# A change to a kernel

A Trainium2 kernel in Tile. Each change is traced through the code before it is run; then its result is given, and at the end why.

## The inputs

From the reference program:

~~~python
kernel_name = 'mk_flamingo_gated_d4_seqx_r4_a2a067'
~~~

The reference program's inputs, by name, type and shape:

~~~text
x: float32 [16, 128, 256]
ctx_1024: float32 [16, 128, 256]
fside_Bx1xSxS2_0: float32 [16, 1, 128, 128]
mask_BxSxS2_bk0: bool [16, 128, 128]
mask_BxS2_bk0: bool [16, 128]
g_xattn: float32 [4]
g_ffn: float32 [4]
L0_xattn_Wq: float32 [256, 256]
L0_xattn_bq: float32 [256]
L0_xattn_Wk: float32 [256, 256]
L0_xattn_bk: float32 [256]
L0_xattn_Wv: float32 [256, 256]
L0_xattn_bv: float32 [256]
L0_xattn_Wo: float32 [256, 256]
L0_xattn_bo: float32 [256]
L0_ffn_router_w: float32 [8, 256]
L0_ffn_gate_w: float32 [8, 704, 256]
L0_ffn_up_w: float32 [8, 704, 256]
L0_ffn_down_w: float32 [8, 256, 704]
L1_xattn_Wq: float32 [256, 256]
L1_xattn_bq: float32 [256]
L1_xattn_Wk: float32 [256, 256]
L1_xattn_bk: float32 [256]
L1_xattn_Wv: float32 [256, 256]
L1_xattn_bv: float32 [256]
L1_xattn_Wout: float32 [256, 256]
L1_xattn_bout: float32 [256]
L1_ffn_gate_w: float32 [8, 256]
L1_ffn_gate_bias: float32 [8]
L1_ffn_w1: float32 [8, 512, 256]
L1_ffn_w2: float32 [8, 256, 512]
L1_ffn_w3: float32 [8, 512, 256]
L1_ffn_sw1: float32 [512, 256]
L1_ffn_sw2: float32 [256, 512]
L1_ffn_sw3: float32 [512, 256]
L2_xattn_Wq: float32 [256, 256]
L2_xattn_bq: float32 [256]
L2_xattn_Wk: float32 [256, 256]
L2_xattn_bk: float32 [256]
L2_xattn_Wv: float32 [256, 256]
L2_xattn_bv: float32 [256]
L2_xattn_Wo: float32 [256, 256]
L2_xattn_bo: float32 [256]
L2_ffn_phi_w: float32 [2048, 256]
L2_ffn_phi_b: float32 [2048]
L2_ffn_expert_w: float32 [64, 256, 256]
L2_ffn_expert_b: float32 [64, 256]
L3_xattn_W_Q: float32 [256, 1024]
L3_xattn_W_K: float32 [256, 1024]
L3_xattn_W_V: float32 [256, 1024]
L3_xattn_W_O: float32 [1024, 256]
L3_ffn_Wq: float32 [256, 512]
L3_ffn_bq: float32 [512]
L3_ffn_bn_gamma: float32 [64]
L3_ffn_bn_beta: float32 [64]
L3_ffn_sub_key0: float32 [32, 32]
L3_ffn_sub_key1: float32 [32, 32]
L3_ffn_expert_down: float32 [256, 256]
L3_ffn_expert_up: float32 [256, 256]
~~~

## The kernel

This version passes the check below. Parts that the changes do not touch are left out, as marked.

~~~python
from contextlib import ExitStack
import numpy as np
import concourse.bacc as bacc
import concourse.bass as bass
import concourse.tile as tile
from concourse import mybir
from concourse._compat import with_exitstack
from concourse.bass_utils import run_bass_kernel_spmd
from concourse.masks import make_identity
F32 = mybir.dt.float32
I32 = mybir.dt.int32
BF16 = mybir.dt.bfloat16
AF = mybir.ActivationFunctionType
ALU = mybir.AluOpType
AX = mybir.AxisListType
P = 128
B, S, D = 16, 128, 256
NH = 16
NG, GT = 4, 512
ENGINES = {mybir.EngineType.PE, mybir.EngineType.Activation, mybir.EngineType.DVE, mybir.EngineType.Pool}
HUGE = 2.0 ** 100
SENT = -1.0e30
FOUND = 1.0e30
# ... lines 24 to 29 stand in the diff
    const = ctx.enter_context(tc.tile_pool(name="const", bufs=1))
    resid = ctx.enter_context(tc.tile_pool(name="resid", bufs=1))
    xtp = ctx.enter_context(tc.tile_pool(name="xtp", bufs=4))
    wp = ctx.enter_context(tc.tile_pool(name="wp", bufs=4))
    small = ctx.enter_context(tc.tile_pool(name="small", bufs=6))
    row = ctx.enter_context(tc.tile_pool(name="row", bufs=4))
    psum = ctx.enter_context(tc.tile_pool(name="psum", bufs=8, space=bass.MemoryType.PSUM))
    def bank(name):
        return psum.tile([P, 512], F32, tag="ps", name=name)
    def broadcast(ap, n):
        return ap.rearrange("(o n) -> o n", o=1).to_broadcast([P, n])
    xb = [resid.tile([P, D], F32, tag=f"x{b}", name=f"x{b}") for b in range(B)]
    def load_x(b):
        nc.sync.dma_start(out=xb[b], in_=a["x"][b])
    for b in range(2):
        load_x(b)
    gates = const.tile([P, 8], F32, name="gates")
    nc.sync.dma_start(out=gates[:, 0:4], in_=broadcast(a["g_xattn"], 4))
    nc.sync.dma_start(out=gates[:, 4:8], in_=broadcast(a["g_ffn"], 4))
    nc.scalar.activation(gates, gates, AF.Tanh)
    def gate_x(layer):
        return gates[:, layer : layer + 1]
    def gate_f(layer):
        return gates[:, 4 + layer : 5 + layer]
    ident = const.tile([P, P], F32, name="ident")
    make_identity(nc, ident)
    nhalf = const.tile([P, 1], F32, name="nhalf")
    nc.gpsimd.memset(nhalf, -0.5)
    ones = const.tile([P, P], F32, name="ones")
    nc.gpsimd.memset(ones, 1.0)
    before = const.tile([P, P], F32, name="before")
    nc.gpsimd.affine_select(
        out=before, in_=ones, compare_op=ALU.is_gt, fill=0.0, base=0, pattern=[[1, P]], channel_multiplier=-1
    )
    def counting(n, step, name):
        i = const.tile([P, n], I32, name=f"{name}i")
        nc.gpsimd.iota(i, pattern=[[step, n]], base=0, channel_multiplier=0)
        f = const.tile([P, n], F32, name=name)
        nc.vector.tensor_copy(f, i)
        return f
    count = counting(P, 1, "count")
    steps = counting(16, P, "steps")
    tiles = counting(2 * B, P, "tiles")
    parti = const.tile([P, 1], I32, name="parti")
    nc.gpsimd.iota(parti, pattern=[[0, 1]], base=0, channel_multiplier=1)
    part = const.tile([P, 1], F32, name="part")
    nc.vector.tensor_copy(part, parti)
    pari = const.tile([P, 1], I32, name="pari")
    nc.vector.tensor_scalar(pari, parti, 4, 1, ALU.arith_shift_right, ALU.bitwise_and)
    parity = const.tile([P, 2], F32, name="parity")
    nc.vector.tensor_copy(parity[:, 1:2], pari)
    nc.vector.tensor_scalar(parity[:, 0:1], parity[:, 1:2], -1.0, 1.0, ALU.mult, ALU.add)
    part1 = const.tile([P, 1], F32, name="part1")
    nc.vector.tensor_scalar(part1, part, 1.0, None, ALU.add)
    sparei = const.tile([P, NBLK1], I32, name="sparei")
    nc.gpsimd.iota(sparei, pattern=[[P, NBLK1]], base=2 * B * S + 1, channel_multiplier=1)
    spare = const.tile([P, NBLK1], F32, name="spare")
    nc.vector.tensor_copy(spare, sparei)
    normed = [tc.dram_tile([B * S, D], F32, name=f"normed{i}") for i in range(2)]
    spill = tc.dram_tile([B, P, 2048], F32, name="spill")
    results = [tc.dram_tile([(2 * B + n) * S, D], F32, name=f"results{i}") for i, n in enumerate((NBLK0, NBLK1))]
    def load_slot(src, cols, name, queue=nc.sync):
        t = wp.tile([P, WSLOT], F32, tag="w", name=name)
        queue.dma_start(out=t[:, 0:cols], in_=src)
        return t
    aw = {}
    def load_attention(layer):
        t = wp.tile([P, WSLOT], F32, tag="w", name=f"aw{layer}")
        src = a[f"aw{layer}"]
        nc.sync.dma_start(out=t[:, 0:2560], in_=src[:, 0:2560])
        nc.sync.dma_start(out=t[:, 3340:3596], in_=broadcast(a[f"bv{layer}"], D))
        tgbo = t[:, 3072:3328]
        nc.sync.dma_start(out=tgbo, in_=broadcast(a[f"bo{layer}"], D))
        wo = t[:, 2560:3072].rearrange("p (c m) -> p c m", c=2)
        bqk = t[:, 3328:3332].rearrange("p (n c) -> p n c", n=2)
        for i in range(2):
            for j in range(4):
                r = slice(64 * i + 16 * j, 64 * i + 16 * (j + 1))
                part = src[32 * j : 32 * j + 16, :]
                nc.sync.dma_start(
# ... lines 110 to 119 left out
        nc.vector.tensor_scalar(tgbo, tgbo, gate_x(layer), None, ALU.mult)
        packed = []
        for n, at in enumerate((3600, 0)):
# ... lines 123 to 129 left out
        aw[layer] = dict(
# ... lines 131 to 134 left out
    ctxp = ctx.enter_context(tc.tile_pool(name="ctxp", bufs=2))
    ctxT = {}
    def load_context(g):
        t = ctxp.tile([P, 2, GT], F32, tag="ctxT", name="ctxT")
        nc.sync.dma_start(out=t, in_=a["ctxT"][:, :, g * GT : (g + 1) * GT])
        ctxT[g] = t
# ... lines 141 to 145 left out
    def rsqrt(dst, src, eps):
        n = src.shape[-1]
        ve = small.tile([P, n], F32, tag=f"ve{n}", name="ve")
        nc.gpsimd.tensor_scalar(ve, src, eps, 1.0, ALU.add, ALU.mult)
        nc.gpsimd.tensor_tensor(dst, ve, nhalf.to_broadcast([P, n]), ALU.pow)
    def mean_rstd(src, eps=1e-5):
        st = small.tile([P, 6], F32, tag="st", name="st")
        nc.vector.bn_stats(out=st, in_=src)
# ... lines 154 to 158 left out
    def transposed(src, dst):
        pt = bank("pt")
        for c in range(2):
            nc.tensor.transpose(pt[:, c * P : (c + 1) * P], src[:, c * P : (c + 1) * P], ident)
        nc.scalar.copy(dst, pt[:, 0:256].rearrange("p (c t) -> p c t", c=2))
    class Norm:
# ... lines 165 to 169 left out
        def apply(self, b):
            mv, rs = self.known.pop(b)
            xn = self.keep[b] if self.keep is not None else row.tile([P, D], F32, tag="xn", name="xn")
            nc.vector.tensor_scalar(xn, xb[b], mv[:, 0:1], rs, ALU.subtract, ALU.mult)
            if self.store is not None:
# ... lines 175 to 195 left out
    def xattn64(layer, wqk, wvo, bias, after=()):
# ... lines 197 to 201 left out
        with ExitStack() as es:
            gp = es.enter_context(tc.tile_pool(name=f"qkv{layer}", bufs=2))
            ap = es.enter_context(tc.tile_pool(name=f"att{layer}", bufs=2))
            kTs, qTs, vs, xnTs, probs, oTs = {}, {}, {}, {}, {}, {}
            def keys(g, c):
                if c == 0:
                    if g + 1 < NG:
                        load_context(g + 1)
                    kTs[g] = wp.tile([P, WSLOT], F32, tag="w", name="kT")[:, 0:4096].rearrange("p (c t) -> p c t", c=8)
# ... lines 211 to 291 left out
            def output(b):
# ... lines 293 to 296 left out
                add_gated(b, po[:, 0:D], gate_x(layer))
# ... lines 298 to 320 left out
    def xattn16(layer, bias=None, after=None, joining=None):
        w = aw[layer]
        G = 2
        gt = G * S
        after, logits, choose = after
        with ExitStack() as es:
            gp = es.enter_context(tc.tile_pool(name=f"qkv{layer}", bufs=2))
            ap = es.enter_context(tc.tile_pool(name=f"att{layer}", bufs=2))
# ... lines 329 to 353 left out
            def value_rows(b):
# ... lines 355 to 365 left out
                if b % 4 == 3 and (b // 4 + 2 <= NG or layer < 2):
# ... lines 367 to 382 left out
            def fetch(b):
                src, picks, _ = joining
                joined[b] = []
                for i in range(picks):
                    y = gp.tile([P, D], F32, tag=f"got{i}", name=f"got{i}", bufs=4)
                    r0 = (i * B + b) * S
                    nc.sync.dma_start(out=y, in_=src[r0 : r0 + S, :])
# ... lines 390 to 398 left out
            def scores(b):
# ... lines 400 to 411 left out
                for j in range(4):
                    sc = banks[j].rearrange("p (c k) -> p c k", c=4)
                    if bias is None:
# ... lines 415 to 425 left out
            def exps(b):
# ... lines 427 to 429 left out
                for j, sc in enumerate(tiles):
                    e = sc
                    if bias is None:
# ... lines 433 to 440 left out
            def normalise(b):
                rec = sums.pop(b)
                nc.vector.reciprocal(rec, rec)
                if bias is not None:
# ... lines 445 to 448 left out
            def turn(b):
                for j, e in enumerate(probs[b]):
# ... lines 451 to 454 left out
                    if bias is None and j % 2 == 0:
# ... lines 456 to 478 left out
            def add(b):
                add_gated(b, outs.pop(b)[:, 0:D], gate_x(layer))
            added = {}
            bias_load = bias_make = None
            if bias is not None:
# ... lines 484 to 486 left out
            sign = 1.0 if bias is None else -1.0
            if joining is not None:
                for b in range(3):
                    fetch(b)
            stages = (
# ... lines 492 to 495 left out
                (0, join if joining is not None else None),
# ... lines 497 to 512 left out
            with tc.manual_schedule(engines=ENGINES):
                for t in range(-1, B + 9):
                    for lag, stage in stages:
# ... lines 516 to 520 left out
                        if stage is not None and 0 <= t - lag < B:
# ... lines 522 to 532 left out
    class Routing:
        def __init__(self, layer, pool, npicks, nblk, wr):
            self.layer, self.pool, self.nblk, self.wr = layer, pool, nblk, wr
# ... lines 536 to 554 left out
        def solve(self):
            nblk, cum = self.nblk, self.cum
            with tc.tile_pool(name=f"solve{self.layer}", bufs=1) as pool:
                self.fill(pool, nblk, cum)
        def fill(self, pool, nblk, cum):
            pn = bank("pn")
            nc.tensor.matmul(pn[:, 0:8], lhsT=ones, rhs=cum[:, B, :], start=True, stop=True)
            rank = bank("rank")
            nc.tensor.matmul(
                rank[:, 0 : B * 8], lhsT=before, rhs=self.all.rearrange("p b e -> p (b e)"), start=True, stop=False
            )
            nc.tensor.matmul(
                rank[:, 0 : B * 8], lhsT=ones, rhs=cum[:, 0:B, :].rearrange("p b e -> p (b e)"),
                start=False, stop=True,
            )
            over = pool.tile([P, 8, 16], F32, name="over")
            ends = []
            for i in range(4):
                t = pool.tile([P, 16], F32, tag=f"ends{i}", name=f"ends{i}")
                nc.gpsimd.memset(t[:, 0:8], 0.0)
                ends.append(t)
            nc.vector.tensor_tensor(
                over, pn[:, 0:8].unsqueeze(2).to_broadcast([P, 8, 16]),
                steps.unsqueeze(1).to_broadcast([P, 8, 16]), ALU.is_gt,
            )
            nc.vector.tensor_reduce(ends[0][:, 8:16], over, AX.X, ALU.add)
            for i in range(3):
                nc.vector.tensor_tensor(
                    ends[i + 1][:, 8:16], ends[i][:, 8:16], ends[i][:, 8 - (1 << i) : 16 - (1 << i)], ALU.add
                )
            end = ends[3]
            place = pool.tile([P, B, 8], F32, name="place")
            nc.vector.scalar_tensor_tensor(
                place, end[:, 7:15].unsqueeze(1).to_broadcast([P, B, 8]), float(P),
                rank[:, 0 : B * 8].rearrange("p (b e) -> p b e", e=8), ALU.mult, ALU.add,
            )
            n = len(self.masks)
            at = pool.tile([P, n, B], F32, name="at")
            for i, m in enumerate(self.masks):
                own = pool.tile([P, B, 8], F32, tag="own", name="own")
                nc.vector.tensor_tensor(own, place, m, ALU.mult)
                nc.vector.tensor_reduce(at[:, i, :], own, AX.X, ALU.add)
            ati = pool.tile([P, n * B], I32, name="ati")
            nc.vector.tensor_copy(ati, at.rearrange("p n b -> p (n b)"))
            blki = pool.tile([P, n * B], I32, name="blki")
            nc.vector.tensor_scalar(blki, ati, 7, None, ALU.arith_shift_right)
            rowi = pool.tile([P, n * B], I32, name="rowi")
            nc.vector.tensor_scalar(rowi, ati, P - 1, None, ALU.bitwise_and)
            blk = pool.tile([P, n * B], F32, name="blk")
            nc.vector.tensor_copy(blk, blki)
            row = pool.tile([P, n * B], F32, name="row")
            nc.vector.tensor_copy(row, rowi)
            inblk = pool.tile([P, n * B, nblk], F32, name="inblk")
            nc.vector.tensor_tensor(
                inblk, blk.unsqueeze(2).to_broadcast([P, n * B, nblk]),
                count[:, 0:nblk].unsqueeze(1).to_broadcast([P, n * B, nblk]), ALU.is_equal,
            )
            high = pool.tile([P, n * B, nblk], BF16, name="high")
            nc.vector.tensor_tensor(
                high, inblk, tiles[:, 0 : n * B].unsqueeze(2).to_broadcast([P, n * B, nblk]), ALU.mult
            )
            low = pool.tile([P, n * B, nblk], BF16, name="low")
            nc.vector.tensor_scalar(low, inblk, part1, None, ALU.mult)
            found = bank("found")
            for i in range(n * B):
                hot = pool.tile([P, P], BF16, tag="hot", name="hot", bufs=4)
                nc.vector.tensor_scalar(hot, count, row[:, i : i + 1], None, ALU.is_equal)
                for k, t in enumerate((high, low)):
                    nc.tensor.matmul(
                        found[:, 0:nblk], lhsT=hot, rhs=t[:, i, :],
                        start=(i == 0 and k == 0), stop=(i == n * B - 1 and k == 1),
                    )
            tok = pool.tile([P, nblk], I32, name="tok")
            nc.vector.tensor_scalar(tok, found[:, 0:nblk], -1.0, None, ALU.add)
            self.source = self.pool.tile([P, nblk], I32, name="source")
            nc.vector.tensor_scalar(self.source, tok, B * S - 1, None, ALU.bitwise_and)
            idle = pool.tile([P, nblk], F32, name="idle")
            nc.vector.scalar_tensor_tensor(idle, found[:, 0:nblk], 0.0, spare[:, 0:nblk], ALU.is_equal, ALU.mult)
            self.target = self.pool.tile([P, nblk], I32, name="target")
            nc.vector.tensor_tensor(self.target, tok, idle, ALU.add)
            past = pool.tile([P, nblk, 8], F32, name="past")
            nc.vector.tensor_tensor(
                past, end[:, 8:16].unsqueeze(1).to_broadcast([P, nblk, 8]),
                count[:, 0:nblk].unsqueeze(2).to_broadcast([P, nblk, 8]), ALU.is_le,
            )
            expert = pool.tile([P, nblk], F32, name="expert")
            nc.vector.tensor_reduce(expert, past, AX.X, ALU.add)
# ... lines 642 to 648 stand in the diff
        table = src.rearrange("e p c -> (e p) c")
# ... lines 650 to 667 stand in the diff
                tokens[j] = xT
            def gate_up(j, cut):
                i0, m = cut
                wgu = weights[j][:, 0 : 4 * inter].rearrange("p (g c i) -> p c g i", g=2, c=2)
                if i0 == 0:
                    hidden[j] = mp.tile([P, inter], F32, tag="h", name="h")
                pg = bank("pg")
                for k in range(2):
                    nc.tensor.matmul(
                        pg[:, 0 : 2 * m].rearrange("p (g i) -> p g i", g=2), lhsT=tokens[j][:, k, :],
                        rhs=wgu[:, k, :, i0 : i0 + m], start=(k == 0), stop=(k == 1),
                    )
                sg = mp.tile([P, 256], F32, tag="sg", name="sg", bufs=3)
                nc.scalar.activation(sg[:, 0:m], pg[:, 0:m], AF.Silu)
                nc.vector.tensor_tensor(hidden[j][:, i0 : i0 + m], sg[:, 0:m], pg[:, m : 2 * m], ALU.mult)
            def turn_hidden(j):
                h = hidden.pop(j)
                hT = mp.tile([P, nic, P], F32, tag="hT", name="hT")
                for c0 in range(0, nic, 4):
                    pt = bank("pt")
                    n = min(4, nic - c0)
                    for c in range(n):
                        m = min(P, inter - (c0 + c) * P)
                        nc.tensor.transpose(
                            pt[0:m, c * P : (c + 1) * P], h[:, (c0 + c) * P : (c0 + c) * P + m], ident
                        )
                    full = min(n, inter // P - c0)
                    nc.scalar.copy(hT[:, c0 : c0 + full, :], pt[:, 0 : full * P].rearrange("p (c t) -> p c t", c=full))
                    if full < n:
                        nc.vector.tensor_copy(hT[0:m, c0 + full, :], pt[0:m, full * P : n * P])
                hiddenT[j] = hT
            def down(j):
                wd = weights.pop(j)[:, 4 * inter : width].rearrange("p (c d) -> p c d", c=nic)
                hT = hiddenT.pop(j)
                pd = bank("pd")
                for ic in range(nic):
                    m = min(P, inter - ic * P)
                    nc.tensor.matmul(
                        pd[:, 0:D], lhsT=hT[0:m, ic, :], rhs=wd[0:m, ic, :], start=(ic == 0), stop=(ic == nic - 1)
                    )
                y = mp.tile([P, D], F32, tag="y", name="y", bufs=3)
                nc.vector.tensor_copy(y, pd[:, 0:D])
                i = nc.gpsimd.indirect_dma_start(
                    out=results[layer], in_=y, in_offset=None,
                    out_offset=bass.IndirectOffsetOnAxis(ap=routing.target[:, j : j + 1], axis=0),
# ... lines 713 to 734 stand in the diff
        wd = t[:, 4 * inter : 4 * inter + nic * D].rearrange("p (c d) -> p c d", c=nic)
        with tc.tile_pool(name="shared", bufs=2) as mp:
            hTs = {}
            def gate_up(g):
                hTs[g] = mp.tile([P, nic, GT], F32, tag="hT", name="hT")
                for ic in range(nic):
                    ps = [bank("pg"), bank("pu")]
                    for i in range(2):
                        for k in range(2):
                            nc.tensor.matmul(
                                ps[i], lhsT=wgu[:, i, k, ic * P : (ic + 1) * P], rhs=xnT[g][:, k, :],
                                start=(k == 0), stop=(k == 1),
                            )
                    sg = mp.tile([P, GT], F32, tag="sg", name="sg", bufs=3)
                    nc.scalar.activation(sg, ps[0], AF.Silu)
                    nc.vector.tensor_tensor(hTs[g][:, ic, :], sg, ps[1], ALU.mult)
            def down(g):
                hT = hTs.pop(g)
                for i in range(4):
                    pd = bank("pd")
                    for ic in range(nic):
                        nc.tensor.matmul(
                            pd[:, 0:D], lhsT=hT[:, ic, i * S : (i + 1) * S], rhs=wd[:, ic, :],
                            start=(ic == 0), stop=(ic == nic - 1),
                        )
                    add_gated(4 * g + i, pd[:, 0:D], gate)
            pipeline(NG, gate_up, down)
    def attention_ffn0():
        with tc.tile_pool(name="r0", bufs=1) as rp:
            wr = rp.tile([P, 2, 8], F32, name="wr0")
            nc.sync.dma_start(out=wr, in_=a["rw0"])
            routing = Routing(0, rp, 1, NBLK0, wr)
            vals = [rp.tile([P, 16], F32, tag=f"lg{i}", name=f"lg{i}") for i in range(2)]
            for t in vals:
                nc.gpsimd.memset(t, SENT)
            turned = {}
            def into(b):
                turned[b] = rp.tile([P, 2, P], F32, tag="rT", name="rT", bufs=2)
                return turned[b]
            def logits(b):
                nc.vector.tensor_copy(vals[b % 2][:, 0:8], routing.logits(b, turned.pop(b)))
            def choose(b):
# ... lines 777 to 783 stand in the diff
            wr = rp.tile([P, 2, 8], F32, name="wr1")
            nc.sync.dma_start(out=wr, in_=a["rw1"])
            gb = rp.tile([P, 8], F32, name="gb1")
            nc.sync.dma_start(out=gb, in_=broadcast(a["gb1"], 8))
            routing = Routing(1, rp, 2, NBLK1, wr)
            vals = [rp.tile([P, 16], F32, tag=f"lg{i}", name=f"lg{i}") for i in range(2)]
            for t in vals:
                nc.gpsimd.memset(t, SENT)
            weights = [const.tile([P, B], F32, tag=f"wt{i}", name=f"wt{i}") for i in range(2)]
            xnT = {}
            into = in_groups(xnT, 4, lambda: xtp.tile([P, 2, GT], F32, tag="xnT", name="xnT"))
            known = {}
            def logits(b):
                pr = routing.logits(b, xnT[b // 4][:, :, b % 4 * S : (b % 4 + 1) * S])
                red = small.tile([P, 1], F32, tag="red1", name="red")
                nc.vector.tensor_reduce(red, pr, AX.X, ALU.max, negate=True)
                lg = small.tile([P, 8], F32, tag="lg1", name="lg")
                tot = small.tile([P, 1], F32, tag="tot1", name="tot")
                nc.scalar.activation(lg, pr, AF.Exp, bias=red, accum_out=tot)
                known[b] = lg, tot
            def choose(b):
                lg, tot = known.pop(b)
                nc.vector.reciprocal(tot, tot)
                nc.vector.scalar_tensor_tensor(vals[b % 2][:, 0:8], lg, tot, gb, ALU.mult, ALU.add)
                nc.vector.tensor_tensor(tot, tot, gate_f(1), ALU.mult)
                routing.choose(b, vals[b % 2])
                for t, m in zip(weights, routing.masks):
                    own = small.tile([P, 8], F32, tag="own1", name="own")
                    nc.vector.scalar_tensor_tensor(own, lg, tot, m[:, b, :], ALU.mult, ALU.mult)
                    nc.vector.tensor_reduce(t[:, b : b + 1], own, AX.X, ALU.add)
            attention1((Norm(into, store=normed[1]), logits, choose), joining)
            ws = load_slot(a["we1"][8], 3072, "ws")
# ... lines 816 to 822 stand in the diff
            kept = es.enter_context(ExitStack())
            kp = kept.enter_context(tc.tile_pool(name="keep", bufs=1))
            keep = [kp.tile([P, D], F32, tag=f"k{b}", name=f"k{b}") for b in range(B)]
            norm, xnT = norm_stage(keep)
            attention2((norm, None, None), joining)
            yp = es.enter_context(tc.tile_pool(name="soft", bufs=1))
            pb = yp.tile([P, 2048], F32, name="phib")
            nc.sync.dma_start(out=pb, in_=broadcast(a["phib"], 2048))
            phi = load_slot(a["phi"], 4096, "phi")[:, 0:4096].rearrange("p (c n) -> p c n", c=2)
            yt = [yp.tile([P, 2, D], F32, tag=f"yt{c}", name=f"yt{c}") for c in range(8)]
            top = yp.tile([P, B, 2, 32], F32, name="top")
            xtT, ews, ebs, xs, xsT = {}, {}, {}, {}, {}
            def load_experts(n):
                ews[n] = load_slot(a["ew2"][n], 4096, f"ew{n}")[:, 0:4096].rearrange("p (e c d) -> p e c d", e=8, c=2)
            def slots_norm(n, dp):
                for m in range(0 if n == 0 else n + 2, min(8, n + 3)):
                    load_experts(m)
                ebs[n] = dp.tile([P, 2, D], F32, tag="eb", name="eb", bufs=2)
                for i in range(2):
                    e0 = 8 * n + 4 * i
                    nc.sync.dma_start(
                        out=ebs[n][:, i, :], in_=a["eb2"][e0 : e0 + 4].unsqueeze(1).to_broadcast([4, 32, D])
                    )
                pt = bank("pt")
                for i in range(2):
                    c = n % 4 * 2 + i
                    for k in range(2):
                        nc.tensor.transpose(
                            pt[:, i * D + k * P : i * D + (k + 1) * P], xtT[n // 4][:, k, c * P : (c + 1) * P], ident
                        )
                t = dp.tile([P, 2, D], F32, tag="xs", name="xs", bufs=2)
                nc.vector.tensor_scalar(t, pt.rearrange("p (i d) -> p i d", i=2), -33000.0, 65000.0, ALU.max, ALU.min)
                mv = small.tile([P, 2, 2], F32, tag="mv2", name="mv2")
                for i in range(2):
                    st = small.tile([P, 6], F32, tag="st", name="st")
                    nc.vector.bn_stats(out=st, in_=t[:, i, :])
                    nc.vector.bn_aggr(out=mv[:, i, :], in_=st)
                rs = small.tile([P, 2], F32, tag="rs2", name="rs2")
                rsqrt(rs, mv[:, :, 1], 1e-5)
                nm = small.tile([P, 2], F32, tag="nm2", name="nm2")
                nc.vector.scalar_tensor_tensor(nm, mv[:, :, 0], -1.0, rs, ALU.mult, ALU.mult)
                for i in range(2):
                    nc.scalar.activation(t[:, i, :], t[:, i, :], AF.Tanh, bias=nm[:, i : i + 1], scale=rs[:, i : i + 1])
                xs[n] = t
            def slots_turn(n, dp):
                x = xs.pop(n)
                pt = bank("pt")
                for i in range(2):
                    for k in range(2):
                        c = 2 * i + k
                        nc.tensor.transpose(pt[:, c * P : (c + 1) * P], x[:, i, k * P : (k + 1) * P], ident)
                t = dp.tile([P, 4, P], F32, tag="xsT", name="xsT", bufs=2)
                nc.scalar.copy(t, pt.rearrange("p (c t) -> p c t", c=4))
                xsT[n] = t
            def slots_expert(n, dp):
                t = xsT.pop(n)
                py = bank("py")
                for i in range(2):
                    for k in range(2):
                        for j in range(4):
                            nc.tensor.matmul(
                                py[32 * j : 32 * (j + 1), i * D : (i + 1) * D],
                                lhsT=t[:, 2 * i + k, 32 * j : 32 * (j + 1)],
                                rhs=ews[n][:, 4 * i + j, k, :], start=(k == 0), stop=(k == 1),
                            )
                nc.vector.tensor_tensor(yt[n], py.rearrange("p (i d) -> p i d", i=2), ebs.pop(n), ALU.add)
            slots = (slots_norm, slots_turn, slots_expert)
            cws = {}
            def fetch(n):
                cw = wp.tile([P, WSLOT], F32, tag="w", name="cw")[:, 0:4096].rearrange("p (i m) -> p i m", i=2)
                nc.sync.dma_start(out=cw, in_=spill[2 * n : 2 * n + 2].rearrange("i p m -> p i m"))
                for i in range(2):
                    cws[2 * n + i] = cw[:, i, :]
            with ExitStack() as es2:
                dp = es2.enter_context(tc.tile_pool(name="disp", bufs=3))
                acc, ds = {}, {}
                def dispatch(u):
                    hf, b = divmod(u, B)
                    lg = dp.tile([P, 1024], F32, tag="lg", name="lg", bufs=2)
                    tok = slice((b % 4) * S, (b % 4 + 1) * S)
# ... lines 903 to 950 left out
            with tc.tile_pool(name="comb", bufs=3) as cp:
# ... lines 952 to 1000 left out
    def attention_ffn3():
        norm, xnT = norm_stage()
        attention3(after=[norm.whole])
        with ExitStack() as es:
# ... lines 1005 to 1072 left out
            def head_mean(dst, src):
                s = kp.tile([P, 1], F32, tag="hs", name="hs")
                nc.vector.tensor_reduce(s, src, AX.X, ALU.add)
# ... lines 1076 to 1098 left out
                both = ctxp.tile([P, 2, 4, S], F32, tag="ctxT", name="both")
# ... lines 1100 to 1151 left out
            def mix(b):
                pr, rest = picked.pop(b)
                we = bank("we")
                for h in range(8):
                    nc.tensor.matmul(
                        we[:, 0:D], lhsT=ident, rhs=pr[:, h].rearrange("p i k -> p (i k)"), start=(h == 0), stop=(h == 7)
                    )
                    if h == 0:
                        nc.tensor.matmul(we[:, D - 1 : D], lhsT=ident, rhs=rest, start=False, stop=False)
                ew = pp.tile([P, D], F32, tag="ew", name="ew")
                nc.vector.tensor_tensor(ew, eh[b], we[:, 0:D], ALU.mult)
# ... lines 1163 to 1180 left out
    def attention1(after, joining):
        load_attention(1)
        with tc.tile_pool(name="rel", bufs=3) as rp:
            loaded = {}
            def load(b):
                m = rp.tile([P, S], a["mask"].dtype, tag="m", name="m")
                nc.sync.dma_start(out=m, in_=a["mask"][b])
                r = rp.tile([P, S], F32, tag="r", name="r")
                nc.sync.dma_start(out=r, in_=a["rel"][b])
                loaded[b] = m, r
# ... lines 1191 to 1199 left out
            xattn16(1, (load, make), after, joining)
    def attention3(after):
        wa = load_slot(a["wqk3"], 4096, "wqk3", nc.gpsimd)
        wb = load_slot(a["wvo3"], 4096, "wvo3", nc.gpsimd)
        with tc.tile_pool(name="kpm", bufs=1) as rp:
# ... lines 1205 to 1212 left out
        xattn16(0, after=after)
    def attention2(after, joining):
        load_attention(2)
        xattn16(2, after=after, joining=joining)
# ... lines 1217 to 1233 left out
def _experts(gate, up, down):
    inter = gate.shape[1]
    nic = -(-inter // P)
    d = np.zeros((down.shape[0], nic * P, down.shape[1]), down.dtype)
    d[:, :inter] = down.swapaxes(1, 2)
    return np.concatenate([_rows(gate.swapaxes(1, 2), 2), _rows(up.swapaxes(1, 2), 2), _rows(d, nic)], axis=-1)
def layout(i):
# ... lines 1241 to 1243 left out
    shared = [np.concatenate([i[f"L1_ffn_{w}"], i[f"L1_ffn_s{w}"][None]]) for w in ("w1", "w3", "w2")]
    arrays = dict(
# ... lines 1246 to 1248 left out
        ctxT=i["ctx_1024"].reshape(B * S, 2, P).transpose(2, 1, 0),
# ... lines 1250 to 1256 left out
        we0=_experts(i["L0_ffn_gate_w"], i["L0_ffn_up_w"], i["L0_ffn_down_w"]),
# ... lines 1258 to 1262 left out
        we1=_experts(*shared),
# ... lines 1264 to 1297 left out
~~~

## The check

Each version is built for the chip and then run in the instruction-level simulator with its race detector on. The run must end, and the outputs must be finite and agree with the reference within bounds. A version can fail by a data race, a semaphore race, a deadlock, NaN or inf, wrong values, a read of memory that it has not written, or a refusal by the build. The simulator fills memory that was never written with NaN and refuses most reads of bytes that still belong to an earlier tile. Tile gives a tile its slot at its first write; tiles of one tag take their slots in the order in which the code first writes them, while other ready work may be reordered; a deadlock over slots is found when the kernel is built.

## Change 1, to the kernel above

~~~diff
--- before.py
+++ after.py
@@ -24,6 +24,8 @@
 WSLOT = 4352
 NBLK0 = B * S // P + 7
 NBLK1 = 2 * B * S // P + 7
+FEW0 = B * S // P + 4
+FEW1 = 2 * B * S // P + 4
 @with_exitstack
 def flamingo_gated(ctx: ExitStack, tc: tile.TileContext, a, out):
     nc = tc.nc
@@ -642,7 +644,9 @@
             nc.vector.tensor_scalar(expert, expert, 7.0, float(P), ALU.min, ALU.mult)
             self.rows = self.pool.tile([P, nblk], I32, name="rows")
             nc.vector.tensor_scalar(self.rows, expert, part, None, ALU.add)
-    def sorted_experts(routing, src, inter, lead=None):
+            self.used = self.pool.tile([P, 1], I32, name="used")
+            nc.vector.tensor_copy(self.used, end[:, 15:16])
+    def sorted_experts(routing, src, inter, few, lead=None):
         layer, nblk = routing.layer, routing.nblk
         nic = (inter + P - 1) // P
         width = 4 * inter + nic * D
@@ -650,18 +654,25 @@
         cuts = [(i0, min(256, inter - i0)) for i0 in range(0, inter, 256)]
         with ExitStack() as es:
             mp = es.enter_context(tc.tile_pool(name=f"moe{layer}", bufs=2))
-            weights, tokens, hidden, hiddenT = {}, {}, {}, {}
+            weights, again, tokens, hidden, hiddenT = {}, {}, {}, {}, {}
             def fetch(out, of, rows, j):
                 nc.gpsimd.indirect_dma_start(
                     out=out, out_offset=None, in_=of,
                     in_offset=bass.IndirectOffsetOnAxis(ap=rows[:, j : j + 1], axis=0),
                 )
             def load(j):
-                w = wp.tile([P, WSLOT], F32, tag="w", name=f"we{layer}")
+                load_weights(j)
+                load_tokens(j)
+            def load_weights(j):
+                w = again.get(j)
+                if w is None:
+                    w = wp.tile([P, WSLOT], F32, tag="w", name=f"we{layer}")
                 fetch(w[:, 0:width], table, routing.rows, j)
-                xr = mp.tile([P, D], F32, tag="xr", name="xr", bufs=3)
+                weights[j] = w
+            def load_tokens(j):
+                xr = mp.tile([P, D], F32, tag="xr", name="xr", bufs=5)
                 fetch(xr, normed[layer], routing.source, j)
-                weights[j], tokens[j] = w, xr
+                tokens[j] = xr
             def turn_tokens(j):
                 xT = mp.tile([P, 2, P], F32, tag="xT", name="xT")
                 transposed(tokens[j], xT)
@@ -713,22 +724,41 @@
                 )
                 tc.declare_no_dep(i.ins, group=f"results{layer}", reason="each row of results is written once")
                 tc.add_to_no_dep_group(f"results{layer}", i.ins)
-            for t in range(-3, nblk + 1):
-                if 0 <= t + 3 < nblk:
-                    load(t + 3)
-                if t == -1 and lead is not None:
-                    lead()
-                if 0 <= t < nblk:
-                    gate_up(t, cuts[0])
-                if 0 <= t - 1 < nblk:
-                    turn_hidden(t - 1)
-                if 0 <= t + 1 < nblk:
-                    turn_tokens(t + 1)
-                if 0 <= t < nblk:
-                    for cut in cuts[1:]:
-                        gate_up(t, cut)
-                if 0 <= t - 1 < nblk:
-                    down(t - 1)
+            def blocks(first, last, ahead):
+                for t in range(first - 1, last + 1):
+                    if ahead == 3 and first + 3 <= t + 3 < last:
+                        load(t + 3)
+                    if first <= t < last:
+                        gate_up(t, cuts[0])
+                    if first <= t - 1 < last:
+                        turn_hidden(t - 1)
+                    if first <= t + 1 < last:
+                        turn_tokens(t + 1)
+                    if first <= t < last:
+                        for cut in cuts[1:]:
+                            gate_up(t, cut)
+                    if first <= t - 1 < last:
+                        down(t - 1)
+                    if ahead < 3 and first + 2 <= t + 1 < last:
+                        load_weights(t + 1)
+            for j in range(2):
+                load(j)
+            if lead is not None:
+                lead()
+            used = nc.values_load(
+                routing.used[0:1, 0:1], min_val=1, max_val=nblk,
+                skip_runtime_bounds_check_because="it only steers the branch",
+            )
+            with tc.If(used > few):
+                for j in range(few, nblk):
+                    load_tokens(j)
+                for j in range(few, few + 2):
+                    load_weights(j)
+                for j in range(few, nblk - 2):
+                    again[j + 2] = weights[few + (j - few) % 2]
+                blocks(few, nblk, 2)
+            load(2)
+            blocks(0, few, 3)
     def shared_expert(t, inter, xnT, gate):
         nic = inter // P
         wgu = t[:, 0 : 4 * inter].rearrange("p (g c i) -> p g c i", g=2, c=2)
@@ -777,7 +807,7 @@
                 routing.choose(b, vals[b % 2])
             attention0((Norm(into, store=normed[0]), logits, choose))
             routing.solve()
-            sorted_experts(routing, a["we0"], 704)
+            sorted_experts(routing, a["we0"], 704, FEW0)
         return results[0], 1, lambda i, b: gate_f(0)
     def attention_ffn1(joining):
         with tc.tile_pool(name="r1", bufs=1) as rp:
@@ -816,7 +846,7 @@
             routing.solve()
             def shared():
                 shared_expert(ws, 512, xnT, gate_f(1))
-            sorted_experts(routing, a["we1"][0:8], 512, shared)
+            sorted_experts(routing, a["we1"][0:8], 512, FEW1, shared)
         return results[1], 2, lambda i, b: weights[i][:, b : b + 1]
     def attention_ffn2(joining):
         with ExitStack() as es:
~~~

### Trace

1. The hunks, in order.
- Constants: `FEW0` = 16+4 = 20, `FEW1` = 32+4 = 36; `NBLK0` = 23, `NBLK1` = 39.
- `fill`: new I32 tile `used` [P,1] in `self.pool`, copied from `end[:, 15:16]`.
- `load` splits into `load_weights` (tag "w", pool `wp`, 4 slots, reuse through `again`) and `load_tokens` (tag "xr", bufs 3 to 5).
- The block loop becomes `blocks(first, last, ahead)`. Loads 0 and 1 come first, then `lead()`, `values_load`, a `tc.If` over blocks `few..nblk-1`, then `load(2)` and `blocks(0, few, 3)`.
- The two callers pass `FEW0` and `FEW1`.

2. What does `used` hold? `ends[0][:, 8:16]` is the block count per expert: `over` counts the steps 0, 128, ... below the token count. Three shifted adds (1, 2, 4) make the inclusive prefix sum, so `end[:, 15]` is the total of used blocks. VectorE writes it before the new copy, which converts a small whole fp32 number to I32 in SBUF, a legal operand. `end` lives in the `solve` pool and is read inside `fill`. `used` lives in `rp`, which stays open around `sorted_experts`. Layer 0 gives 16 to 23 and layer 1 gives 32 to 39, inside `min_val=1, max_val=nblk`. One limit is old: `steps` has 16 entries, so a count above 2048 would saturate, and an expert gets at most 2048 tokens.

3. Is skipping the tail right? Used blocks are 0..used-1. With `used <= few`, blocks `few..nblk-1` hold only idle rows, whose `target` is `tok + idle`, a spare row from `2*B*S` upwards. `fetch(b)` reads `src[r0 : r0 + S, :]` with `r0 = (i * B + b) * S`, at most row 4095, so skipped spare rows are never read. With `used > few` all three tail blocks run. Both branches cover every real row.

4. The branch by hand, layer 0 (`few` = 20, `nblk` = 23). `load_tokens` 20, 21, 22; `load_weights` 20, 21 into fresh tiles; `range(20, 21)` gives `again[22] = weights[20]`. Then `blocks(20, 23, 2)`:
- t=19: `turn_tokens(20)`; `22 <= 20` is false.
- t=20: `gate_up(20)`, `turn_tokens(21)`; `22 <= 21` is false.
- t=21: `gate_up(21)`, `turn_hidden(20)`, `turn_tokens(22)`, `down(20)`, then `load_weights(22)`.
- t=22: `gate_up(22)`, `turn_hidden(21)`, `down(21)`.
- t=23: `turn_hidden(22)`, `down(22)`.

Does the reload overwrite weights still needed? `down(20)` is the last reader of tile 20 and is traced before `load_weights(22)`, so Tile orders the write after those matmuls. `gate_up(22)` is traced after the reload and waits on it. Layer 1 is the same with 36, 37, 38.

5. The main part, `blocks(0, 20, 3)`. At t=-1, `3 <= 2` is false, so block 2 comes from the explicit `load(2)`. t=0 loads 3, t=16 loads 19, t=17 loads nothing, and t=20 runs `down(19)`. `again` holds only key 22, so each of these loads takes a fresh tile. Every block 0..19 is loaded once and computed once.

6. Tag "xr". xr0 and xr1 are written before the branch and read by `turn_tokens` after it. The branch adds three. That is 2+3 = 5 live tiles, and `bufs=5` fits exactly. Growth is 2 × 1024 bytes per partition plus the small `used` tile; the total cannot be formed with pools left out. xT, h and hT alternate two slots as in step 4: xT22 is written at t=21 after xT20's last read at t=20.

7. Tag "w", layer 0, four slots. w0 and w1 stay live across the branch; w20 and w21 take the other two. Is any earlier tile still live? `aw0` is read in attention 0, traced before `routing.solve()`. `load_attention(1)` is the first line of `attention1`, traced later. Any prefetch in lines 141 to 145 or 1217 to 1233 is left out. In the passing loop w0..w3 were all written before `down(0)` (t=0 loads 3, t=1 runs `down(0)`), so four slots were already required there, and an earlier tile held across would have deadlocked it. The new peak is also four. After the branch, w2 and w3 take the slots of w20 and w21, whose readers lie inside the branch; w4 waits for `down(0)`, which needs only w0.

8. Tag "w", layer 1. `ws` is written first, then w0 and w1: three slots. `lead()` runs `shared_expert`, the only reader of `ws`, and is traced before the `If`. So `ws` is free once `down(3)` of the shared expert ends, which depends on nothing later. w36 takes the fourth slot and w37 the slot of `ws`. Moving `load(2)` behind the branch keeps the count at four. No cycle appears in the order of first writes: ws, w0, w1, w36, w37, w2.

9. Slots handed across the branch edge. w37 waits on readers outside the `If`, and w2, w3, xr2.. wait on readers inside it that may not run. The `If` is scheduled as one unit that nothing outside interleaves with, and the readers of `ws` are all traced before it. How Tile settles waits for a skipped body, and whether it accepts a release that crosses the edge, the Trainium skill does not say. The same holds for PSUM tag "ps": eight slots, every bank in the branch is written and read there, each group opens with `start=(k == 0)` or `start=(ic == 0)`.

10. In-flight DMAs. The gathers into w0, w1, xr0, xr1 may still run while the branch starts. Their destinations are slots the branch does not touch (steps 6 to 8), and their sources `table`, `normed`, `routing.rows`, `routing.source` are only read. The scatters of `down` share a no-dependency group; each real row has one (token, pick) owner, and spare rows are `2*B*S + 128*j + p`, distinct per block and partition, so reordering tail before head changes no overlap. Later readers `fetch(b)` are tracked DMAs on `results`, not in the group. Completion of these DMAs is not issue order, so that edge rests on Tile's waits, including those on scatters inside the branch.

11. `values_load` reads `routing.used[0:1, 0:1]`, I32 in SBUF, written by the copy of step 2 and traced after it. Its implementation is not printed. No wait was removed with the old loop; `lead()` only moves ahead of `load(2)`.

12. Weighing. No printed line gives a wrong index, an unwritten read or a slot shortage: "xr" fits at 5 of 5 and "w" at 4 of 4. What stays possible is a build refusal or slot deadlock at the `If` edge, which depends on unseen builder behaviour, and a small SBUF overflow. The riskiest new access is the reload into tile 20, closed by `load_weights(t + 1)` standing after `down(t - 1)` in `blocks`. The forecast is a pass.

Verdict before the run: it passes the check (chance of passing: 66 in 100).

### Result

The version passed the check. It also gave the right result on a Trainium2 chip.

## Why change 1 passed

A near version deadlocked:

~~~text
DeadlockException: Deadlock detected!
Tile ctxT_4642 (needed by I-4643, InstDMACopy from kernel.py::141) is waiting for a slot of tag 'ctxT' (without tag= or offset=, a tile's tag is its name) of pool 'ctxp' (bufs=2); all of that tag's slots are held by ctxT_1788, ctxT_2326.
Tile we0_2805 (needed by I-2804, BassTileConditionalBlock from kernel.py::747) is waiting for a slot of tag 'w' of pool 'wp' (bufs=4); only 2 of that tag's slots are held (by we0_2781, we0_2789), but this control-flow block can't start until as many are free as its body uses.
If the tiles on a line above must be live at the same time, raise bufs= for their tag or give some of them another tag.
[cut]
~~~

From that version to this one:

~~~diff
--- before.py
+++ after.py
@@ -655,5 +655,5 @@
         with ExitStack() as es:
             mp = es.enter_context(tc.tile_pool(name=f"moe{layer}", bufs=2))
-            weights, tokens, hidden, hiddenT = {}, {}, {}, {}
+            weights, again, tokens, hidden, hiddenT = {}, {}, {}, {}, {}
             def fetch(out, of, rows, j):
                 nc.gpsimd.indirect_dma_start(
@@ -665,5 +665,7 @@
                 load_tokens(j)
             def load_weights(j):
-                w = wp.tile([P, WSLOT], F32, tag="w", name=f"we{layer}")
+                w = again.get(j)
+                if w is None:
+                    w = wp.tile([P, WSLOT], F32, tag="w", name=f"we{layer}")
                 fetch(w[:, 0:width], table, routing.rows, j)
                 weights[j] = w
@@ -738,5 +740,5 @@
                     if first <= t - 1 < last:
                         down(t - 1)
-                    if ahead == 2 and first + 2 <= t + 1 < last:
+                    if ahead < 3 and first + 2 <= t + 1 < last:
                         load_weights(t + 1)
             for j in range(2):
@@ -744,10 +746,15 @@
             if lead is not None:
                 lead()
-            used = nc.values_load(routing.used[0:1, 0:1], min_val=1, max_val=nblk, skip_runtime_bounds_check_because="x")
+            used = nc.values_load(
+                routing.used[0:1, 0:1], min_val=1, max_val=nblk,
+                skip_runtime_bounds_check_because="it only steers the branch",
+            )
             with tc.If(used > few):
                 for j in range(few, nblk):
-                    if j < few + 2:
-                        load_weights(j)
                     load_tokens(j)
+                for j in range(few, few + 2):
+                    load_weights(j)
+                for j in range(few, nblk - 2):
+                    again[j + 2] = weights[few + (j - few) % 2]
                 blocks(few, nblk, 2)
             load(2)
~~~

The change could most easily have broken on tag "w" of pool `wp` (bufs=4) at the `tc.If`. The deciding rule comes from the message: a control-flow block cannot start until as many slots are free as its body uses, beyond any that its tiles already hold. Here the slot of block 20, which the body itself would free after `down(20)`, did not count.

`for j in range(2): load(j)` writes two weight tiles that are read only after the branch, so two of the four slots are free at entry. In the near version every `load_weights` call made a fresh tile, so the body used three, for blocks 20, 21 and 22. The message shows `we0_2805` waiting while `we0_2781` and `we0_2789`, likely those two early loads, hold their slots. Their readers come after the branch, so the wait cannot end. The `ctxT_4642` line is likely a later wait stuck behind it.

The same `wp.tile` call stands in the passing kernel, guarded by `w = again.get(j)`. `again[j + 2] = weights[few + (j - few) % 2]` sends block 22 into the tile of block 20, so the body uses two tiles and 2 + 2 = 4. The reload is safe because `load_weights(t + 1)` follows `down(t - 1)`, the last reader of that tile.

The trace in hindsight. Step 7 decided it: w0 and w1 live across the branch, with w20 and w21 in the other two slots, 4 of 4. Step 4 found the reuse `again[22] = weights[20]` behind that count, but treated it only as an overwrite risk and not as what lets the block start. One side claim of step 7 does not hold: that the old loop required four slots, so that an earlier tile held across would have deadlocked it. With three slots w3 could have waited for `down(0)`, which needs only w0, as step 7 itself says of w4. The verdict does not need that claim. Step 9 did not have the rule for when the block can start; the message supplies it, and by it "xr" also fits, with 2 held and 3 used in 5. Steps 6, 7 and 11 rested on left-out pools, prefetch lines and `values_load`; the pass settles space, slots and the build. Which way each branch went in the runs is not shown.

To carry over. When a change puts tile allocations inside `tc.If`, count per tag the tiles live across the block that its body does not use, plus the slots its body uses, and compare the sum with `bufs`. The slots are not always as many as the tiles: the passing branch writes three "xT" tiles in two slots, with none of that tag live across it. In the near version a slot that the body itself would free did not let the block start.
